# A change to a kernel

A Trainium2 kernel in raw Bass. Each change is traced through the code before it is run; then its result is given, and at the end why.

## The reference

~~~python
import numpy as np
import jax
import jax.numpy as jnp
def _softmax(x, axis=-1):
    return jax.nn.softmax(x, axis=axis)
def _gelu(x):
    return jax.nn.gelu(x, approximate=True)
def _silu(x):
    return jax.nn.silu(x)
def _sigmoid(x):
    return jax.nn.sigmoid(x)
def _layernorm(x, axis=-1, eps=1e-5):
    m = jnp.mean(x, axis=axis, keepdims=True)
    v = jnp.var(x, axis=axis, keepdims=True)
    return (x - m) / jnp.sqrt(v + eps)
def _scatter_add(tgt, idx, src, axis=0):
    return tgt.at[idx].add(src)
def _segment_sum(src, seg, n):
    return jax.ops.segment_sum(src, seg, n)
kernel_name = 'mk_adj_resnorm_d1_adj_64_16c427'
def setup_inputs(seed: int = 0):
    np.random.seed(seed)
    _w = jnp.asarray
    def _rec_inputs():
        import jax
        import jax.numpy as jnp
        _gk = jax.random.key(seed)
        x = -9.806e-05 + 1 * jax.random.normal(jax.random.fold_in(_gk, 1), (8192, 64), jnp.float32)
        _a = jax.random.bernoulli(jax.random.fold_in(_gk, 2), 0.00195312, (8192, 8192))
        _a = jnp.logical_or(_a, jnp.swapaxes(_a, -1, -2))
        _a = jnp.logical_or(_a, jnp.eye(8192, dtype=bool))
        _af = _a.astype(jnp.float32)
        adj = _af
        return x, adj
    x, adj = _rec_inputs()
    def _L0_gnn_setup():
        import jax, jax.numpy as jnp
        import numpy as np
        N, D_IN, D_OUT = (8192, 64, 64)
        MAX_NEIGH = 100
        DECAY = 0.5
        key = jax.random.key(seed)
        k1, k2, k3, k4 = jax.random.split(key, 4)
        stdv = 1.0 / np.sqrt(D_OUT)
        inputs = {'input': jax.random.normal(k1, (N, D_IN), dtype=jnp.float32), 'adj': jax.random.randint(k2, (N, N), 0, 2).astype(jnp.float32), 'weight': jax.random.uniform(k3, (D_IN, D_OUT), minval=-stdv, maxval=stdv, dtype=jnp.float32), 'bias': jax.random.uniform(k4, (D_OUT,), minval=-stdv, maxval=stdv, dtype=jnp.float32)}
        return inputs
    _L0_gnn_all = _L0_gnn_setup()
    _L0_gnn_in = {k: v for k, v in _L0_gnn_all.items() if k in ('weight', 'bias', )}
    del _L0_gnn_all
    return {
        "x": x,
        "adj": adj,
        "L0_gnn_weight": _L0_gnn_in["weight"],
        "L0_gnn_bias": _L0_gnn_in["bias"],
    }
def reference(x, adj, L0_gnn_weight, L0_gnn_bias):
    import jax
    import jax.numpy as jnp
    def _L0_gnn_ref(input, adj, weight, bias):
        import jax, jax.numpy as jnp
        import numpy as np
        N, D_IN, D_OUT = (8192, 64, 64)
        MAX_NEIGH = 100
        DECAY = 0.5
        support = input @ weight
        mask = (adj != 0).astype(support.dtype)
        rank = jnp.cumsum(mask, axis=1)
        deg = rank[:, -1:]
        k = jnp.minimum(deg, float(MAX_NEIGH))
        pos = rank - (deg - k)
        w = mask * jnp.where(pos > 0, DECAY ** (k - pos), 0.0)
        out = w @ support + bias
        return out
    x = _layernorm(x + _L0_gnn_ref(x, adj, L0_gnn_weight, L0_gnn_bias), axis=-1)
    return x
_drawn_inputs = setup_inputs
def setup_inputs(seed=0):
    import zlib
    import numpy as np
    out = dict(_drawn_inputs(seed))
    spreads = {}
    factors = {}
    for name, (base, spread) in spreads.items():
        noise = np.random.default_rng([zlib.crc32(name.encode()), seed]).standard_normal(out[name].shape)
        drawn = base * np.exp(spread * noise) if base else spread * noise
        out[name] = jnp.asarray(drawn.astype(out[name].dtype))
    for name, factor in factors.items():
        out[name] = (out[name] * factor).astype(out[name].dtype)
    return out
~~~

## The kernel

This version passes the check below. Parts that the changes do not touch are left out, as marked.

~~~python
def bass_decayed_graph_layernorm(nc, x_columns, adj_blocks, weight, bias, out):
    from contextlib import ExitStack
    from concourse import mybir
    fp32, bf16, fp16 = mybir.dt.float32, mybir.dt.bfloat16, mybir.dt.float16
    u16, i32 = mybir.dt.uint16, mybir.dt.int32
    ALU = mybir.AluOpType
    ACT = mybir.ActivationFunctionType
    AX = mybir.AxisListType
    P = 128
    D, N = x_columns.shape
    GROUPS, BLOCKS, ROWS = adj_blocks.shape[1], adj_blocks.shape[3], adj_blocks.shape[4]
    CHAINS = 2
    CS = range(CHAINS)
    SLABS = N // (ROWS * CHAINS)
    PAIRS = N // P // 2
    STEPS = SLABS * PAIRS
    BANK = 512
    HALVES = ROWS // BANK
    TILES = ROWS // P
    HI, LO, OVER = 0, 1, 2
    UNITS = 4
    MASKS = 7
# ... lines 23 to 30 stand in the diff
    MAX_NEIGH = 100
    OWN = 128
    START = 255
    SPENT = START - MAX_NEIGH
    ABSENT = OWN + SPENT
    ONE = (134 << 7) - 128
    SMALL = 127 - MAX_NEIGH
    TOP = 14
    BIAS, MANTISSA = 127, 23
    EPS = 1e-5
    HALF = N // 2
# ... lines 42 to 49 stand in the diff
        def sb(name, shape, dt):
            return ctx.enter_context(nc.sbuf_tensor(name, shape, dt))
        def pb(name, shape, dt):
            return ctx.enter_context(nc.psum_tensor(name, shape, dt))
        def sem(name):
# ... lines 55 to 75 stand in the diff
        sup_left = sb("sup_left", [P, CHAINS, PARTS, D], fp16)
        left_unscaled = sb("left_unscaled", [P, D], fp32)
        count_hi = sb("count_hi", [P, P], bf16)
# ... lines 79 to 85 stand in the diff
        halves = [sb(f"halves{c}", [P, TILES, 6], fp32) for c in CS]
        moments = [sb(f"moments{c}", [P, TILES, 2], fp32) for c in CS]
# ... lines 88 to 113 stand in the diff
        x_left_made = sem("x_left_made")
        sup_summed = sem("sup_summed")
        left_summed = sem("left_summed")
        step_kept = sem("step_kept")
        left_kept = sem("left_kept")
        scale_steps = sem("scale_steps")
        largest_found = sem("largest_found")
        turned_made = sem("turned_made")
        scales_spread = sem("scales_spread")
        scales_made = sem("scales_made")
# ... lines 124 to 135 stand in the diff
        left_weighed = sem("left_weighed")
        summed = [sem(f"summed{c}") for c in CS]
        sums_copied = [sem(f"sums_copied{c}") for c in CS]
        turns_made = [sem(f"turns_made{c}") for c in CS]
        norm_steps = [sem(f"norm_steps{c}") for c in CS]
        inverted = [sem(f"inverted{c}") for c in CS]
        stored = [sem(f"stored{c}") for c in CS]
        stored_last = [sem(f"stored_last{c}") for c in CS]
        def number(b, i):
            return 2 * i + (b == HI)
        rounds = []
        for i in range(STEPS):
            rounds += [(LO, i), (HI, i)]
            if i > 0 and i % PAIRS == 0:
                rounds.append((OVER, i // PAIRS - 1))
        rounds.append((OVER, SLABS - 1))
        def chains_of(b, i):
            return (1, 0) if b == LO and i > 1 and i % PAIRS == 1 else (0, 1)
        units = [(c, i, TWO) for i in range(0, STEPS - TWO, TWO) for c in CS]
        units += [(c, i, 1) for i in range(STEPS - TWO, STEPS) for c in CS]
        unit_of = {(c, i + k): (u, k) for u, (c, i, pairs) in enumerate(units) for k in range(pairs)}
        masks_made = [(i + k, c) for c, i, pairs in units for k in range(pairs)]
# ... lines 158 to 168 stand in the diff
        def _(sp):
            def load(u):
                c, i, pairs = units[u]
                if u >= UNITS:
                    c_before, i_before, pairs_before = units[u - UNITS]
                    sp.wait_ge(mask_ready[c_before], i_before + pairs_before)
                g, k = divmod(i, TWO)
# ... lines 176 to 198 stand in the diff
                  .then_inc(stored_last[c], 16)
            for c in CS:
                sp.wait_ge(stored[c], (SLABS - 1) * 16)
                sp.wait_ge(stored_last[c], 16)
        @block.gpsimd
        def _(pool):
            def step(made):
                made.then_inc(const_steps, 1)
            step(pool.memset(count_hi[:, :], 0.0))
            step(pool.memset(count_lo[:, :], 0.0))
# ... lines 209 to 234 stand in the diff
                               base=-D, pattern=[[-1, D]], channel_multiplier=1).then_inc(consts_made, 1)
            pool.memset(ones_f[:, :], 1.0).then_inc(consts_made, 1)
# ... lines 237 to 280 stand in the diff
                    .then_inc(inverted[c], 1)
            def store(slab, c):
# ... lines 283 to 301 stand in the diff
                    if slab > 0 and n == NORM_LAST[c]:
                        store(slab - 1, c)
            for c in CS:
# ... lines 305 to 315 stand in the diff
            act.wait_ge(left_summed, 1)
# ... lines 317 to 323 stand in the diff
                act.activation(wts_left[:, :].bitcast(u16), count[0][:, :], ACT.Relu,
                               bias=shift[:, 1:2], scale=float(OWN)).then_inc(left_weighed, 1)
# ... lines 326 to 335 stand in the diff
            for b, i in rounds:
                if b == OVER:
                    weigh_left(i)
                    continue
                for c in chains_of(b, i):
                    weigh(b, i, c)
                if i == 0 and b == HI:
                    act.wait_ge(scales_made, 1)
# ... lines 344 to 352 stand in the diff
            for c in CS:
                copy_sums(SLABS - 1, c)
        @block.vector
        def _(dve):
            def compare(i, c):
                j, (u, k) = i % MASKS, unit_of[c, i]
# ... lines 359 to 373 stand in the diff
                if i % PAIRS == 0:
                    dve.wait_ge(consts_made, CONSTS)
                    dve.tensor_scalar(of, of, start[WINDOW, 0:1], None, ALU.subtract).then_inc(carried[c], 1)
# ... lines 377 to 414 stand in the diff
            def take_scales():
                dve.wait_ge(scales_spread, 1)
# ... lines 417 to 442 stand in the diff
                for t in range(TILES):
                    now = dve.bn_stats(halves[c][:, t, :], y[c][:, t, :])
                now.then_inc(norm_steps[c], 1)
                dve.wait_ge(norm_steps[c], slab * NORM + STATS)
                for t in range(TILES):
                    now = dve.bn_aggr(moments[c][:, t, :], halves[c][:, t, :])
                now.then_inc(norm_steps[c], 1)
                dve.wait_ge(norm_steps[c], slab * NORM + MOMENTS)
                dve.tensor_scalar(var[c][:, :], moments[c][:, :, 1], EPS, None, ALU.add)\
                   .then_inc(norm_steps[c], 1)
            def norm_last(slab, c):
                dve.wait_ge(norm_steps[c], slab * NORM + VAR)
                dve.tensor_tensor(y[c][:, :, :], y[c][:, :, :],
                                  moments[c][:, :, 0:1].broadcast_to([P, TILES, D]), ALU.subtract)\
                   .then_inc(norm_steps[c], 1)
                dve.wait_ge(norm_steps[c], slab * NORM + CENTRED)
                dve.wait_ge(inverted[c], slab + 1)
# ... lines 460 to 486 stand in the diff
                lower_left(c)
            for i in range(STEPS):
                slab, n = divmod(i, PAIRS)
                wanted = compared_by(min(i + 1, STEPS - 1))
                for c in CS:
                    if i > 1:
# ... lines 493 to 507 stand in the diff
                        norm_first(slab - 1, c)
# ... lines 509 to 517 stand in the diff
                norm_first(SLABS - 1, c)
            for c in CS:
                norm_last(SLABS - 1, c)
        @block.tensor
        def _(pe):
            mm = nc.tensor.matmul
            def halves_of(t):
                return [t[:, h * BANK:(h + 1) * BANK] for h in range(HALVES)]
            def count_pair(b, i, c):
                m = mask[i % MASKS]
                counts = halves_of(count[c])
                if number(b, i) > 0:
                    pe.wait_ge(wts_ready[c], number(b, i))
                if b == LO:
                    if c == 0 and i > 1 and i % PAIRS == 1:
                        pe.wait_ge(left_weighed, i // PAIRS)
                    pe.wait_ge(mask_ready[c], i + 1)
                    for h in range(HALVES):
                        mm(counts[h], count_lo[:, :], m[:, LO, c, h * BANK:(h + 1) * BANK],
                           start=True, stop=False)
                    pe.wait_ge(carried[c], i + 1)
                for h in range(HALVES):
                    now = mm(counts[h], (count_all if b == LO else count_hi)[:, :],
                             m[:, HI, c, h * BANK:(h + 1) * BANK], start=b == HI, stop=True)
# ... lines 542 to 569 stand in the diff
                for h, sums_of in enumerate(halves_of(acc[c])):
# ... lines 571 to 582 stand in the diff
                if b == LO:
                    if n == 0:
                        return [(HI, i - 1)] if i > 0 else []
                    return [] if n == 1 else [(LO, i - 2), (HI, i - 2)] if n == 2 else [(HI, i - 1)]
# ... lines 587 to 607 stand in the diff
                    count_left_over(i)
                    continue
                for c in chains_of(b, i):
                    count_pair(b, i, c)
# ... lines 612 to 631 stand in the diff
    import concourse.bacc as bacc
    import numpy as np
    from concourse import mybir
    from concourse.bass_utils import run_bass_kernel_spmd
    P, GROUP, ROWS = 128, 4, 1024
    x, adj = np.asarray(inputs["x"]), np.asarray(inputs["adj"])
    n = x.shape[0]
    adj_blocks = adj.T.reshape(n // (P * GROUP), GROUP, P, n // ROWS, ROWS)[::-1, ::-1].transpose(3, 0, 2, 1, 4)
    laid_out = {
        "x_columns": x.T,
        "adj_blocks": adj_blocks,
        "weight": np.asarray(inputs["L0_gnn_weight"]),
        "bias": np.asarray(inputs["L0_gnn_bias"]),
# ... lines 645 to 651 left out
    out_shape = (n // ROWS, P, ROWS // P, x.shape[1])
# ... lines 653 to 656 left out
~~~

## The check

Each version is built for the chip and then run in the instruction-level simulator with its race detector on. The run must end, and the outputs must be finite and agree with the reference within bounds. A version can fail by a data race, a semaphore race, a deadlock, NaN or inf, wrong values, a read of memory that it has not written, or a refusal by the build. The simulator fills memory that was never written with NaN and refuses most reads of bytes that still belong to an earlier tile.

## Change 1, to the kernel above

~~~diff
--- before.py
+++ after.py
@@ -23,8 +23,7 @@
     AHEAD = [4, 3, 2, 1]
     TWO = 2
     WINDOW = slice(96, 128)
-    X_LOAD, X_MASK = 20, 28
-    WTS = 6
+    WTS = 3
     TAKE, NORM_FIRST, NORM_LAST = 2, (4, 6), (6, 8)
     PARTS = 2
     assert PARTS * D == P
@@ -42,8 +41,9 @@
     PREP = BANK // D
     PREPS = N // P // PREP
     KEPT = 5
-    CONSTS = 11
-    LEFT = 2 * PAIRS
+    CONSTS = 14
+    LEFT = 2 * PAIRS * CHAINS
+    assert LEFT == P
     ADDED, TURNED, STATS, MOMENTS, VAR, CENTRED, SCALED = range(1, 8)
     NORM = SCALED
     with ExitStack() as ctx:
@@ -55,21 +55,23 @@
             return ctx.enter_context(nc.semaphore(name))
         adj_ring = [sb(f"adj_ring{r}", [P, BLOCKS, ROWS], fp32) for r in range(UNITS)]
         mask = [sb(f"mask{i}", [P, 2, CHAINS, ROWS], bf16) for i in range(MASKS)]
-        left = sb("left", [P, ROWS], bf16)
-        rows = [sb(f"rows{i}", [P, ROWS], bf16) for i in range(2)]
-        wts = [[sb(f"wts{c}_{i}", [P, ROWS], bf16) for i in range(WTS)] for c in CS]
+        mask_rows = [sb(f"mask_rows{i}", [P, ROWS], bf16) for i in range(2)]
+        left_before = [sb(f"left_before{i}", [P, ROWS], bf16) for i in range(2)]
+        wts = [sb(f"wts{i}", [P, 2, CHAINS, ROWS], bf16) for i in range(WTS)]
         wts_left = sb("wts_left", [P, ROWS], bf16)
         x_cols = sb("x_cols", [P, HALF], fp32)
-        x_left = sb("x_left", [P, CHAINS, LEFT], fp32)
-        w_sb = sb("w_sb", [P, D], fp32)
-        largest = sb("largest", [P, PREPS + 1], fp32)
+        x_left = sb("x_left", [P, 2, PAIRS, 2, CHAINS], fp32)
+        w_both = sb("w_both", [P, 2, D], fp32)
+        largest = sb("largest", [P, PREPS], fp32)
         largest_row = sb("largest_row", [P, 1], fp32)
         exponent = sb("exponent", [1, 4], fp32)
-        scales = sb("scales", [P, 3], fp32)
+        scales = sb("scales", [P, 2 + CHAINS], fp32)
         ident = sb("ident", [P, P], fp32)
         both_parts = sb("both_parts", [P, D], fp32)
+        of_half = sb("of_half", [P, CHAINS, D], fp32)
         ones_f = sb("ones_f", [1, P], fp32)
         but_last = sb("but_last", [1, P], fp32)
+        of_chain = sb("of_chain", [1, CHAINS, P], fp32)
         shift = sb("shift", [P, 2], fp32)
         start = sb("start", [P, 1], fp32)
         support = sb("support", [P, PAIRS, 2, PARTS, D], fp16)
@@ -79,7 +81,8 @@
         count_lo = sb("count_lo", [P, P], bf16)
         count_all = sb("count_all", [P, P], bf16)
         count_left = sb("count_left", [P, P], bf16)
-        count_rows = sb("count_rows", [P, P], bf16)
+        count_before = sb("count_before", [P, P], bf16)
+        count_last = [sb(f"count_last{c}", [P, P], bf16) for c in CS]
         bias_sb = sb("bias_sb", [P, 1], fp32)
         sums = [sb(f"sums{c}", [P, ROWS], fp32) for c in CS]
         y = [sb(f"y{c}", [P, TILES, D], fp32) for c in CS]
@@ -88,26 +91,28 @@
         var = [sb(f"var{c}", [P, TILES], fp32) for c in CS]
         inv = [sb(f"inv{c}", [P, TILES], fp32) for c in CS]
         minus_half = sb("minus_half", [P, TILES], fp32)
-        left_adj = sums[1]
         count = [pb(f"count{c}", [P, ROWS], fp32) for c in CS]
         acc = [pb(f"acc{c}", [P, ROWS], fp32) for c in CS]
         prep_bank = [t[:, h * BANK:(h + 1) * BANK] for t in count + acc for h in range(HALVES)]
         kept = [t[:, h * BANK:(h + 1) * BANK] for t in sums for h in range(HALVES)]
         kept.append(y[0][:, :, :].rearrange("p t d -> p (t d)"))
-        left_bank, turned, spread_scales = acc[0][:, 0:D], acc[0][0:1, P:2 * P], acc[0][:, 2 * P:2 * P + 3]
-        prep_steps = [(quarter, b) for first in (0, 1) for b in (LO, HI) for quarter in (first, first + 2)]
+        left_bank, turned = acc[0][:, 0:D], acc[0][0:1, P:2 * P]
+        spread_scales = acc[0][:, 2 * P:2 * P + 2 + CHAINS]
+        prep_steps = [(b, n) for n in range(0, PAIRS // 2, 4) for b in (LO, HI)]
         def of_step(s, part):
-            quarter, b = prep_steps[s]
-            return support[:, quarter * PREP:(quarter + 1) * PREP, b, part, :]
+            b, n = prep_steps[s]
+            return support[:, :, b, part, :].rearrange("p (q n) d -> p q n d", q=2)[:, :, n:n + 4, :]
         def unscaled(s):
-            return (kept[s] if s < KEPT else prep_bank[s]).rearrange("p (t d) -> p t d", d=D)
-        all_scale, up_scale, down_scale = scales[:, 0:1], scales[:, 2:3], scales[:, 1:2]
-        def left_rows(c):
-            return slice(c * LEFT, (c + 1) * LEFT)
+            return (kept[s] if s < KEPT else prep_bank[s]).rearrange("p (n q d) -> p q n d", q=2, d=D)
+        down_scale, up_scale = scales[:, 0:1], scales[:, 1:2]
+        def turned_to(slab, c):
+            return acc[c][:, 0:BANK] if slab < SLABS - 1 else count[1][:, c * BANK:(c + 1) * BANK]
+        def left_scale(c):
+            return scales[:, 2 + c:3 + c]
         const_steps = sem("const_steps")
         consts_made = sem("consts_made")
         tables_made = sem("tables_made")
-        rows_cleared = sem("rows_cleared")
+        w_cleared = sem("w_cleared")
         w_loaded = sem("w_loaded")
         cols_loaded = sem("cols_loaded")
         bias_loaded = sem("bias_loaded")
@@ -124,12 +129,10 @@
         sup_upper = sem("sup_upper")
         sup_lower = sem("sup_lower")
         adj_loaded = [sem(f"adj_loaded{r}") for r in range(UNITS)]
-        left_loaded = sem("left_loaded")
         mask_ready = [sem(f"mask_ready{c}") for c in CS]
-        left_ready = sem("left_ready")
         carried = [sem(f"carried{c}") for c in CS]
-        last_kept = sem("last_kept")
-        row_saved = [sem(f"row_saved{i}") for i in range(MASKS)]
+        mask_rows_saved = [sem(f"mask_rows_saved{i}") for i in range(MASKS)]
+        left_before_saved = [sem(f"left_before_saved{i}") for i in range(WTS)]
         counted = [sem(f"counted{c}") for c in CS]
         wts_ready = [sem(f"wts_ready{c}") for c in CS]
         left_counted = sem("left_counted")
@@ -158,11 +161,8 @@
         def compared_by(i):
             j = min(STEPS, i + AHEAD[min(i // PAIRS, SLABS - 1)]) - 1
             return max(masks_made.index((j, c)) for c in CS) + 1
-        def x_of(slab, c):
-            part, column = divmod((c * SLABS + slab) * ROWS, HALF)
-            return slice(part * D, (part + 1) * D), column
-        def bias_rows(c):
-            return slice((1 - c) * D, (2 - c) * D)
+        def uses(k, i, ring, saved=False):
+            return len([j for j in range(k, i, ring) if not (saved and j % PAIRS == PAIRS - 1)])
         of_groups = adj_blocks.rearrange("s g p b r -> (s g) p b r")
         block = ctx.enter_context(nc.Block())
         @block.sync
@@ -176,23 +176,9 @@
                 sp.dma_start(adj_ring[u % UNITS][:, 0:2 * pairs, :],
                              of_groups[c * SLABS * GROUPS + g, :, 2 * k:2 * (k + pairs), :])\
                   .then_inc(adj_loaded[u % UNITS], 16)
-            def load_left(slab):
-                if slab > 0:
-                    sp.wait_ge(turns_made[1], slab)
-                else:
-                    sp.wait_ge(sup_lower, PREPS)
-                for c in CS:
-                    for k in range(2):
-                        for b, p in ((HI, P - 1), (LO, 0)):
-                            sp.dma_start(left_adj[4 * c + 2 * k + b::8, :],
-                                         adj_blocks[c * SLABS + slab, :, p, 2 * k + b, :])\
-                              .then_inc(left_loaded, 16)
-            sp.dma_start(x_cols[:, :], x_columns.rearrange("d (h n) -> h d n", n=HALF))\
-              .then_inc(cols_loaded, 16)
+            sp.dma_start(x_cols[:, :], x_columns.rearrange("d (h n) -> (d h) n", h=2)).then_inc(cols_loaded, 16)
             for u in range(len(units)):
                 load(u)
-                if u % PAIRS == X_LOAD:
-                    load_left(u // PAIRS)
             for c in CS:
                 sp.wait_ge(norm_steps[c], SLABS * NORM)
                 sp.dma_start(out[c * SLABS + SLABS - 1, :, :, :], y[c][:, :, :])\
@@ -209,26 +195,30 @@
             step(pool.memset(count_all[:, :], -1.0))
             step(pool.memset(ident[:, :], 0.0))
             step(pool.memset(both_parts[:, :], 0.0))
+            step(pool.memset(of_half[:, :, :], 0.0))
             step(pool.memset(but_last[:, :], 1.0))
+            step(pool.memset(of_chain[:, :, :], 0.0))
             step(pool.memset(shift[:, :], -float(OWN * ABSENT)))
             step(pool.memset(start[:, :], 0.0))
-            step(pool.memset(x_left[:, :, :], 0.0))
-            pool.wait_ge(const_steps, 9)
-            for t, later in ((count_hi, 0), (count_lo, 1)):
+            step(pool.memset(x_left[:, :, :, :, :], 0.0))
+            pool.wait_ge(const_steps, 11)
+            for t in (count_hi, count_lo):
                 step(pool.affine_select(out=t[:, :], in_=t[:, :], compare_op=ALU.is_ge, fill=-1.0,
-                                        base=later, pattern=[[1, P]], channel_multiplier=-1))
+                                        base=0, pattern=[[1, P]], channel_multiplier=-1))
             step(pool.affine_select(out=both_parts[:, :], in_=both_parts[:, :], compare_op=ALU.not_equal, fill=1.0,
                                     base=0, pattern=[[-1, D]], channel_multiplier=1))
-            pool.wait_ge(const_steps, 12)
-            for t, later in ((count_hi, 0), (count_lo, 1)):
+            pool.wait_ge(const_steps, 14)
+            for t in (count_hi, count_lo):
                 step(pool.affine_select(out=t[:, :], in_=t[:, :], compare_op=ALU.not_equal,
-                                        fill=float(OWN), base=-later, pattern=[[-1, P]],
-                                        channel_multiplier=1))
-            pool.wait_ge(const_steps, 14)
-            pool.memset(count_hi[:, P - 1:P], 0.0).then_inc(consts_made, 1)
-            pool.memset(count_lo[:, P - 1:P], -1.0 / OWN).then_inc(consts_made, 1)
-            pool.memset(count_all[:, P - 1:P], -1.0 / OWN).then_inc(consts_made, 1)
+                                        fill=float(OWN), base=0, pattern=[[-1, P]], channel_multiplier=1))
+            pool.wait_ge(const_steps, 16)
+            for t in (count_hi, count_lo, count_all):
+                pool.memset(t[:, P - 1:P], -1.0 / OWN).then_inc(consts_made, 1)
             pool.memset(but_last[0:1, P - 1:P], 0.0).then_inc(consts_made, 1)
+            for c in CS:
+                pool.memset(of_chain[0:1, c, c::CHAINS], 1.0).then_inc(consts_made, 1)
+                pool.affine_select(out=of_half[:, c, :], in_=of_half[:, c, :], compare_op=ALU.not_equal, fill=1.0,
+                                   base=-c, pattern=[[-2, D]], channel_multiplier=1).then_inc(consts_made, 1)
             pool.affine_select(out=ident[:, :], in_=ident[:, :], compare_op=ALU.not_equal, fill=1.0,
                                base=0, pattern=[[-1, P]], channel_multiplier=1).then_inc(consts_made, 1)
             pool.affine_select(out=both_parts[:, :], in_=both_parts[:, :], compare_op=ALU.not_equal, fill=1.0,
@@ -237,44 +227,34 @@
             pool.memset(minus_half[:, :], -0.5).then_inc(consts_made, 1)
             pool.affine_select(out=shift[:, 0:1], in_=shift[:, 0:1], compare_op=ALU.not_equal, fill=float(ONE),
                                base=1 - P, pattern=[[0, 1]], channel_multiplier=1).then_inc(consts_made, 1)
+            for c in CS:
+                step(pool.affine_select(out=shift[:, 1:2], in_=shift[:, 1:2], compare_op=ALU.not_equal,
+                                        fill=float(OWN * ((OWN + 1) * START - ABSENT)),
+                                        base=-(4 * (PAIRS - 1) + c), pattern=[[0, 1]], channel_multiplier=1))
+                pool.wait_ge(const_steps, 17 + c)
             pool.affine_select(out=start[:, :], in_=start[:, :], compare_op=ALU.not_equal, fill=float(START),
                                base=1 - P, pattern=[[0, 1]], channel_multiplier=1).then_inc(consts_made, 1)
-            pool.memset(sup_left[:, :, :, :], 0.0).then_inc(consts_made, 1)
-            for t in rows:
-                pool.memset(t[:, :], 0.0).then_inc(rows_cleared, 1)
             pool.wait_ge(consts_made, CONSTS)
             pool.wait_ge(cols_loaded, 16)
-            for c in CS:
-                for h in range(2):
-                    if c + h > 0:
-                        pool.wait_ge(x_left_made, 2 * c + h)
-                    pool.tensor_copy(x_left[h * D:(h + 1) * D, c, h * PAIRS:(h + 1) * PAIRS]
-                                     .rearrange("d (k a) -> d k a", a=2),
-                                     x_cols[h * D:(h + 1) * D, :]
-                                     .rearrange("d (k a) -> d k a", a=2 * P)[:, :, ::2 * P - 1])\
-                        .then_inc(x_left_made, 1)
-            pool.wait_ge(x_left_made, 4)
-            step(pool.memset(count_left[:, :], 0.0))
-            step(pool.memset(count_rows[:, :], 0.0))
-            steps = 16
-            pool.wait_ge(const_steps, steps)
+            for h in range(2):
+                for b in (HI, LO):
+                    column = (1 - b) * P + P - 1
+                    pool.tensor_copy(x_left[:, h, h * PAIRS // 2:(h + 1) * PAIRS // 2, b, :],
+                                     x_cols[:, column::2 * P].rearrange("p (k c) -> p k c", c=1)
+                                     .broadcast_to([P, PAIRS // 2, CHAINS])).then_inc(x_left_made, 1)
+            for t in [count_left, count_before] + count_last:
+                step(pool.memset(t[:, :], 0.0))
+            pool.wait_ge(const_steps, 22)
             def fill(at, value, base, pattern):
-                step(pool.affine_select(out=at, in_=at, compare_op=ALU.not_equal, fill=value,
-                                        base=base, pattern=pattern, channel_multiplier=1))
-            for c in CS:
-                own = count_left[:, left_rows(c)].rearrange("p (k a) -> p k a", a=4)
-                by_pair = count_rows[:, left_rows(c)].rearrange("p (k a) -> p k a", a=2)
-                for at, value, base, pattern in (
-                        (own, OWN + 1.0, 5 - P - 4 * c, [[8, GROUPS], [1, 4]]),
-                        (own[:, 1:GROUPS, 0], 1.0, 8 - P - 4 * c, [[8, GROUPS - 1]]),
-                        (own[:, :, 2], 1.0, 6 - P - 4 * c, [[8, GROUPS]]),
-                        (by_pair[:, :, 1], -1.0, 2 - LEFT - c, [[2, PAIRS]]),
-                        (by_pair[:, 1:PAIRS, 0], -1.0, 2 - LEFT - c, [[2, PAIRS - 1]]),
-                        (by_pair[:, 0:1, 0], 1.0, -(95 + 32 * c), [[0, 1]])):
-                    fill(at, value, base, pattern)
-                    steps += 1
-                    pool.wait_ge(const_steps, steps)
-            pool.memset(minus_half[:, :], -0.5).then_inc(tables_made, 1)
+                return pool.affine_select(out=at, in_=at, compare_op=ALU.not_equal, fill=value,
+                                          base=base, pattern=pattern, channel_multiplier=1)
+            of_pair = count_before.rearrange("p (k b c) -> p k b c", b=2, c=CHAINS)
+            step(fill(of_pair[:, 0:PAIRS - 1, HI, :], OWN + 1.0, -4 - 2 * LO, [[-4, PAIRS - 1], [-1, CHAINS]]))
+            pool.wait_ge(const_steps, 23)
+            fill(of_pair[:, 1:PAIRS, LO, :], 1.0, -4, [[-4, PAIRS - 1], [-1, CHAINS]]).then_inc(tables_made, 1)
+            fill(count_left[:, :], float(OWN), 0, [[-1, P]]).then_inc(tables_made, 1)
+            for c in CS:
+                fill(count_last[c][:, 2 * LO + c:2 * LO + c + 1], 1.0, 1 - P, [[0, 1]]).then_inc(tables_made, 1)
             def invert(slab, c):
                 pool.wait_ge(norm_steps[c], slab * NORM + VAR)
                 pool.tensor_tensor(inv[c][:, :], var[c][:, :], minus_half[:, :], ALU.pow)\
@@ -283,19 +263,28 @@
                 pool.wait_ge(norm_steps[c], slab * NORM + SCALED)
                 pool.dma_start(out[c * SLABS + slab, :, :, :], y[c][:, :, :])\
                     .then_inc(stored[c], 16)
-            def save_row(i):
+            def at_pair(t, n):
+                k = PAIRS - 1 - n
+                return t[4 * k:4 * k + 4, :]
+            def save_mask_rows(i):
                 slab, n = divmod(i, PAIRS)
                 if n == 0 and slab >= 2:
                     pool.wait_ge(left_counted, slab - 1)
-                if i == 0:
-                    pool.wait_ge(rows_cleared, 2)
                 for c in CS:
                     pool.wait_ge(carried[c], i + 1)
-                pool.dma_start(rows[slab % 2][CHAINS * n:CHAINS * (n + 1), :],
-                               mask[i % MASKS][P - 1:P, HI, :, :]).then_inc(row_saved[i % MASKS], 16)
+                pool.dma_start(at_pair(mask_rows[slab % 2], n), mask[i % MASKS][P - 1:P, :, :, :])\
+                    .then_inc(mask_rows_saved[i % MASKS], 16)
+            def save_left_before(i):
+                slab, n = divmod(i, PAIRS)
+                for c in CS:
+                    pool.wait_ge(wts_ready[c], number(HI, i) + 1)
+                pool.dma_start(at_pair(left_before[slab % 2], n), wts[i % WTS][P - 1:P, :, :, :])\
+                    .then_inc(left_before_saved[i % WTS], 16)
             for i in range(STEPS):
                 slab, n = divmod(i, PAIRS)
-                save_row(i)
+                save_mask_rows(i)
+                if n > 0:
+                    save_left_before(i - 1)
                 for c in CS:
                     if slab > 0 and n == NORM_FIRST[c]:
                         invert(slab - 1, c)
@@ -305,11 +294,10 @@
                 invert(SLABS - 1, c)
         @block.scalar
         def _(act):
+            act.wait_ge(w_cleared, 1)
             for h in range(2):
-                act.dma_start(w_sb[h * D:(h + 1) * D, :], weight).then_inc(w_loaded, 16)
-            for h in range(2):
-                act.dma_start(bias_sb[h * D:(h + 1) * D, :], bias.rearrange("(d a) -> d a", a=1))\
-                   .then_inc(bias_loaded, 16)
+                act.dma_start(w_both[h::2, 1 - h, :], weight).then_inc(w_loaded, 16)
+            act.dma_start(bias_sb[D:P, :], bias.rearrange("(d a) -> d a", a=1)).then_inc(bias_loaded, 16)
             for s in range(KEPT):
                 act.wait_ge(sup_summed, s + 1)
                 act.activation(kept[s], prep_bank[s], ACT.Copy).then_inc(step_kept, 1)
@@ -317,7 +305,9 @@
             act.activation(left_unscaled[:, :], left_bank, ACT.Copy).then_inc(left_kept, 1)
             def weigh(b, i, c):
                 act.wait_ge(counted[c], number(b, i) + 1)
-                act.activation(wts[c][number(b, i) % WTS][:, :].bitcast(u16), count[c][:, :], ACT.Relu,
+                if b == LO and i >= WTS and uses(i % WTS, i, WTS, True):
+                    act.wait_ge(left_before_saved[i % WTS], 16 * uses(i % WTS, i, WTS, True))
+                act.activation(wts[i % WTS][:, b, c, :].bitcast(u16), count[c][:, :], ACT.Relu,
                                bias=shift[:, 0:1], scale=float(OWN)).then_inc(wts_ready[c], 1)
             def weigh_left(slab):
                 act.wait_ge(left_counted, slab + 1)
@@ -326,10 +316,9 @@
             def copy_sums(slab, c):
                 act.wait_ge(summed[c], slab + 1)
                 if slab == 0:
-                    act.wait_ge(bias_loaded, 32)
-                of = bias_rows(c)
-                act.activation(sums[c][of, :], acc[c][of, :], ACT.Identity, bias=bias_sb[of, 0:1],
-                               scale=scales[of, 1:2]).then_inc(sums_copied[c], 1)
+                    act.wait_ge(bias_loaded, 16)
+                act.activation(sums[c][D:P, :], acc[c][D:P, :], ACT.Identity, bias=bias_sb[D:P, 0:1],
+                               scale=down_scale[D:P, :]).then_inc(sums_copied[c], 1)
             def make_upper(s):
                 act.activation(of_step(s, 0), unscaled(s), ACT.Copy, scale=up_scale).then_inc(sup_upper, 1)
             act.wait_ge(consts_made, CONSTS)
@@ -344,9 +333,8 @@
                     for s in range(PREPS):
                         make_upper(s)
                     for c in CS:
-                        of = left_rows(c)
-                        act.activation(sup_left[of, c, 0, :], left_unscaled[of, :], ACT.Copy,
-                                       scale=scales[of, 0:1]).then_inc(sup_upper, 1)
+                        act.activation(sup_left[:, c, 0, :], left_unscaled[:, :], ACT.Copy,
+                                       scale=left_scale(c)).then_inc(sup_upper, 1)
                 if b == LO and i > 1 and i % PAIRS == 1:
                     for c in CS:
                         copy_sums(i // PAIRS - 1, c)
@@ -359,15 +347,10 @@
                 if i >= MASKS:
                     for d in CS:
                         dve.wait_ge(counted[d], number(HI, i - MASKS) + 1)
-                    dve.wait_ge(row_saved[j], (i // MASKS) * 16)
+                    dve.wait_ge(mask_rows_saved[j], (i // MASKS) * 16)
                 dve.wait_ge(adj_loaded[u % UNITS], (u // UNITS + 1) * 16)
                 dve.tensor_scalar(mask[j][:, :, c, :], adj_ring[u % UNITS][:, 2 * k:2 * k + 2, :],
                                   0.0, None, ALU.not_equal).then_inc(mask_ready[c], 1)
-            def compare_left(slab):
-                dve.wait_ge(left_loaded, (slab + 1) * 128)
-                if slab > 0:
-                    dve.wait_ge(left_counted, slab)
-                dve.tensor_scalar(left[:, :], left_adj[:, :], 0.0, None, ALU.not_equal).then_inc(left_ready, 1)
             def carry(i, c):
                 of = mask[i % MASKS][WINDOW, HI, c, :]
                 dve.wait_ge(mask_ready[c], i + 1)
@@ -377,38 +360,28 @@
                 else:
                     e = number(LO, i - 1)
                     dve.wait_ge(wts_ready[c], e + 1)
-                    dve.tensor_tensor(of, of, wts[c][e % WTS][WINDOW, :], ALU.subtract).then_inc(carried[c], 1)
-            def keep_last(slab, c):
-                e = number(LO, (slab + 1) * PAIRS - 1)
-                dve.wait_ge(wts_ready[c], e + 1)
-                dve.wait_ge(rows_cleared, 2)
-                dve.tensor_copy(rows[slab % 2][64 + 32 * c:96 + 32 * c, :], wts[c][e % WTS][WINDOW, :])\
-                   .then_inc(last_kept, 1)
+                    dve.tensor_tensor(of, of, wts[(i - 1) % WTS][WINDOW, LO, c, :], ALU.subtract).then_inc(carried[c], 1)
             def find_largest(s):
                 if s < KEPT:
                     dve.wait_ge(step_kept, s + 1)
                 else:
                     dve.wait_ge(sup_summed, s + 1)
-                dve.tensor_reduce(largest[:, s:s + 1], unscaled(s), AX.XY, ALU.max,
-                                  apply_absolute_value=True).then_inc(scale_steps, 1)
-            def find_largest_left():
-                dve.wait_ge(left_kept, 1)
-                dve.tensor_reduce(largest[:, PREPS:PREPS + 1], left_unscaled[:, :], AX.X, ALU.max,
+                dve.tensor_reduce(largest[:, s:s + 1], kept[s] if s < KEPT else prep_bank[s], AX.X, ALU.max,
                                   apply_absolute_value=True).then_inc(scale_steps, 1)
             def find_scales():
-                dve.wait_ge(scale_steps, PREPS + 1)
+                dve.wait_ge(scale_steps, PREPS)
                 dve.tensor_reduce(largest_row[:, :], largest[:, :], AX.X, ALU.max).then_inc(largest_found, 1)
                 dve.wait_ge(turned_made, 1)
                 dve.tensor_reduce(exponent[:, 0:1], turned, AX.X, ALU.max).then_inc(scale_steps, 1)
-                dve.wait_ge(scale_steps, PREPS + 2)
+                dve.wait_ge(scale_steps, PREPS + 1)
                 bits = exponent[:, :].bitcast(i32)
                 dve.tensor_scalar(bits[:, 1:2], bits[:, 0:1], 255 << MANTISSA, None, ALU.bitwise_and)\
                    .then_inc(scale_steps, 1)
-                dve.wait_ge(scale_steps, PREPS + 3)
+                dve.wait_ge(scale_steps, PREPS + 2)
                 least = TOP << MANTISSA
                 dve.tensor_scalar(bits[:, 3:4], bits[:, 1:2], float(least), float((SMALL - TOP) << MANTISSA),
                                   ALU.max, ALU.add).then_inc(scale_steps, 1)
-                dve.wait_ge(scale_steps, PREPS + 4)
+                dve.wait_ge(scale_steps, PREPS + 3)
                 dve.tensor_scalar(bits[:, 2:3], bits[:, 3:4], -1.0,
                                   float((2 * BIAS + SMALL) << MANTISSA), ALU.mult, ALU.add)\
                    .then_inc(scale_steps, 1)
@@ -417,26 +390,25 @@
                 dve.tensor_copy(scales[:, :], spread_scales).then_inc(scales_made, 1)
             def lower(s):
                 dve.wait_ge(sup_upper, s + 1)
-                dve.scalar_tensor_tensor(out=of_step(s, 1), in0=unscaled(s), scalar=up_scale,
-                                         in1=of_step(s, 0), op0=ALU.mult, op1=ALU.subtract)\
-                   .then_inc(sup_lower, 1)
+                for q in range(2):
+                    now = dve.scalar_tensor_tensor(out=of_step(s, 1)[:, q, :, :], in0=unscaled(s)[:, q, :, :],
+                                                   scalar=up_scale, in1=of_step(s, 0)[:, q, :, :],
+                                                   op0=ALU.mult, op1=ALU.subtract)
+                now.then_inc(sup_lower, 1)
             def lower_left(c):
-                of = left_rows(c)
                 dve.wait_ge(sup_upper, PREPS + 1 + c)
-                dve.scalar_tensor_tensor(out=sup_left[of, c, 1, :], in0=left_unscaled[of, :],
-                                         scalar=scales[of, 0:1], in1=sup_left[of, c, 0, :],
+                dve.scalar_tensor_tensor(out=sup_left[:, c, 1, :], in0=left_unscaled[:, :],
+                                         scalar=left_scale(c), in1=sup_left[:, c, 0, :],
                                          op0=ALU.mult, op1=ALU.subtract).then_inc(sup_lower, 1)
-            def add_x(slab, c):
-                of, column = x_of(slab, c)
+            def copy_sums(slab, c):
                 dve.wait_ge(summed[c], slab + 1)
-                dve.scalar_tensor_tensor(out=sums[c][of, :], in0=acc[c][of, :], scalar=scales[of, 1:2],
-                                         in1=x_cols[of, column:column + ROWS], op0=ALU.mult, op1=ALU.add)\
+                dve.tensor_scalar(sums[c][0:D, :], acc[c][0:D, :], down_scale[0:D, :], None, ALU.mult)\
                    .then_inc(norm_steps[c], 1)
             def take_turned(slab, c):
                 dve.wait_ge(turns_made[c], slab + 1)
                 if slab > 0:
                     dve.wait_ge(stored[c], slab * 16)
-                dve.tensor_copy(y[c][:, :, :], acc[c][:, 0:BANK].rearrange("p (t d) -> p t d", d=D))\
+                dve.tensor_copy(y[c][:, :, :], turned_to(slab, c).rearrange("p (t d) -> p t d", d=D))\
                    .then_inc(norm_steps[c], 1)
             def norm_first(slab, c):
                 dve.wait_ge(norm_steps[c], slab * NORM + TURNED)
@@ -460,27 +432,29 @@
                 dve.tensor_tensor(y[c][:, :, :], y[c][:, :, :],
                                   inv[c][:, :].rearrange("p (t a) -> p t a", a=1).broadcast_to([P, TILES, D]),
                                   ALU.mult).then_inc(norm_steps[c], 1)
+            dve.memset(w_both[:, :, :], 0.0).then_inc(w_cleared, 1)
             done = 0
             def compare_upto(wanted):
                 nonlocal done
                 while done < wanted:
                     compare(*masks_made[done])
                     done += 1
+            for s in range(2):
+                find_largest(s)
             compare_upto(2)
-            for s in range(4):
+            for s in range(2, KEPT):
                 find_largest(s)
             compare_upto(3)
             for c in CS:
                 carry(0, c)
+            find_largest(KEPT)
             compare_upto(4)
-            for s in range(4, PREPS):
+            for s in range(KEPT + 1, PREPS):
                 find_largest(s)
-            find_largest_left()
             find_scales()
             for c in CS:
                 carry(1, c)
             take_scales()
-            compare_upto(6)
             for s in range(PREPS):
                 lower(s)
             for c in CS:
@@ -493,15 +467,10 @@
                         carry(i, c)
                     if c == 0:
                         compare_upto(min(wanted, done + (wanted - done) // 2))
-                if slab > 0 and n == 0:
-                    for c in CS:
-                        keep_last(slab - 1, c)
                 compare_upto(wanted)
-                if n == X_MASK:
-                    compare_left(slab)
                 for c in CS:
                     if slab > 0 and n == 1:
-                        add_x(slab - 1, c)
+                        copy_sums(slab - 1, c)
                     if slab > 0 and n == TAKE:
                         take_turned(slab - 1, c)
                     if slab > 0 and n == NORM_FIRST[c]:
@@ -509,9 +478,7 @@
                     if slab > 0 and n == NORM_LAST[c]:
                         norm_last(slab - 1, c)
             for c in CS:
-                keep_last(SLABS - 1, c)
-            for c in CS:
-                add_x(SLABS - 1, c)
+                copy_sums(SLABS - 1, c)
             for c in CS:
                 take_turned(SLABS - 1, c)
             for c in CS:
@@ -542,28 +509,32 @@
                 now.then_inc(counted[c], 1)
             def count_left_over(slab):
                 pe.wait_ge(wts_ready[0], number(HI, min((slab + 1) * PAIRS, STEPS - 1)) + 1)
-                pe.wait_ge(tables_made, 1)
-                pe.wait_ge(left_ready, slab + 1)
-                pe.wait_ge(last_kept, CHAINS * (slab + 1))
+                pe.wait_ge(tables_made, 2 + CHAINS)
+                last = (slab + 1) * PAIRS - 1
+                pe.wait_ge(wts_ready[1], number(HI, last) + 1)
                 for k in range(MASKS):
-                    pe.wait_ge(row_saved[k], len(range(k, (slab + 1) * PAIRS, MASKS)) * 16)
-                for h, counts in enumerate(halves_of(count[0])):
-                    mm(counts, count_left[:, :], left[:, h * BANK:(h + 1) * BANK], start=True, stop=False)
-                for h, counts in enumerate(halves_of(count[0])):
-                    now = mm(counts, count_rows[:, :], rows[slab % 2][:, h * BANK:(h + 1) * BANK],
-                             start=False, stop=True)
+                    pe.wait_ge(mask_rows_saved[k], uses(k, last + 1, MASKS) * 16)
+                for k in range(WTS):
+                    pe.wait_ge(left_before_saved[k], uses(k, last, WTS, True) * 16)
+                for table, moved in ((count_left, mask_rows[slab % 2]), (count_before, left_before[slab % 2])):
+                    for h, counts in enumerate(halves_of(count[0])):
+                        mm(counts, table[:, :], moved[:, h * BANK:(h + 1) * BANK],
+                           start=table is count_left, stop=False)
+                for c in CS:
+                    for h, counts in enumerate(halves_of(count[0])):
+                        now = mm(counts, count_last[c][:, :], wts[last % WTS][:, HI, c, h * BANK:(h + 1) * BANK],
+                                 start=False, stop=c == CHAINS - 1)
                 now.then_inc(left_counted, 1)
             def add_up(b, i, c):
                 slab, n = divmod(i, PAIRS)
-                e = number(b, i)
                 if i == 0:
                     pe.wait_ge(sup_lower, PREPS + CHAINS)
-                pe.wait_ge(wts_ready[c], e + 1)
+                pe.wait_ge(wts_ready[c], number(b, i) + 1)
                 if b == LO and n == 0 and slab > 0:
                     pe.wait_ge(norm_steps[c], (slab - 1) * NORM + TURNED)
                 for h, sums_of in enumerate(halves_of(acc[c])):
                     mm(sums_of, support[:, n, b, :, :].rearrange("p s d -> p (s d)"),
-                       wts[c][e % WTS][:, h * BANK:(h + 1) * BANK],
+                       wts[i % WTS][:, b, c, h * BANK:(h + 1) * BANK],
                        start=b == LO and n == 0, stop=False, skip_group_check=True)
             def add_up_left(slab, c):
                 pe.wait_ge(left_weighed, slab + 1)
@@ -571,12 +542,19 @@
                     now = mm(sums_of, sup_left[:, c, :, :].rearrange("p s d -> p (s d)"),
                              wts_left[:, h * BANK:(h + 1) * BANK], start=False, stop=True, skip_group_check=True)
                 now.then_inc(summed[c], 1)
+            def turn_x(slab, c):
+                for t in range(TILES):
+                    column = slab * ROWS + t * P
+                    mm(turned_to(slab, c)[:, t * D:(t + 1) * D], x_cols[:, column:column + P], of_half[:, c, :],
+                       start=True, stop=False, skip_group_check=True)
             def turn_sums(slab, c):
                 pe.wait_ge(sums_copied[c], slab + 1)
                 pe.wait_ge(norm_steps[c], slab * NORM + ADDED)
+                if slab < SLABS - 1:
+                    turn_x(slab, c)
                 for t in range(TILES):
-                    now = mm(acc[c][:, t * D:(t + 1) * D], sums[c][:, t * P:(t + 1) * P], both_parts[:, :],
-                             start=True, stop=True)
+                    now = mm(turned_to(slab, c)[:, t * D:(t + 1) * D], sums[c][:, t * P:(t + 1) * P],
+                             both_parts[:, :], start=False, stop=True, skip_group_check=True)
                 now.then_inc(turns_made[c], 1)
             def added_after(b, i):
                 n = i % PAIRS
@@ -587,21 +565,18 @@
                 return [] if n < 2 else [(LO, i - 1), (HI, i - 1), (LO, i)] if n == 2 else [(LO, i)]
             pe.wait_ge(w_loaded, 32)
             pe.wait_ge(cols_loaded, 16)
-            for s in range(0, PREPS, 2):
-                for t in range(PREP):
-                    for now in (s, s + 1):
-                        quarter, b = prep_steps[now]
-                        part, tile = divmod(N // P - 1 - 2 * (quarter * PREP + t) - b, HALF // P)
-                        part = slice(part * D, (part + 1) * D)
-                        column = tile * P + (1 if b == LO else 0)
-                        last = mm(prep_bank[now][:, t * D:(t + 1) * D], x_cols[part, column:column + P],
-                                  w_sb[part, :], start=True, stop=True)
-                        if t == PREP - 1:
-                            last.then_inc(sup_summed, 1)
+            for s, (b, n) in enumerate(prep_steps):
+                for t in range(4):
+                    column = HALF - (2 * (n + t) + b + 1) * P
+                    now = mm(prep_bank[s][:, t * P:(t + 1) * P], x_cols[:, column:column + P],
+                             w_both[:, :, :].rearrange("p q d -> p (q d)"), start=True, stop=True)
+                now.then_inc(sup_summed, 1)
             pe.wait_ge(x_left_made, 4)
             pe.wait_ge(step_kept, KEPT)
-            mm(left_bank, x_left[:, :, :].rearrange("p c k -> p (c k)"), w_sb[:, :], start=True, stop=True)\
-                .then_inc(left_summed, 1)
+            for h in range(2):
+                now = mm(left_bank, x_left[:, h, :, :, :].rearrange("p k b c -> p (k b c)"), w_both[:, 1 - h, :],
+                         start=h == 0, stop=h == 1)
+            now.then_inc(left_summed, 1)
             pe.wait_ge(consts_made, CONSTS)
             for b, i in rounds:
                 if b == OVER:
@@ -612,20 +587,26 @@
                     for of in added_after(b, i):
                         add_up(*of, c)
                 if (b, i) == (LO, 0):
+                    pe.wait_ge(left_kept, 1)
                     pe.wait_ge(largest_found, 1)
                     nc.tensor.transpose(turned, largest_row[:, :], ident[:, :]).then_inc(turned_made, 1)
                 if (b, i) == (HI, 0):
-                    pe.wait_ge(scale_steps, PREPS + 5)
-                    mm(spread_scales[:, 0:2], ones_f[:, :], exponent[:, 2:4], start=True, stop=True)
-                    mm(spread_scales[:, 2:3], but_last[:, :], exponent[:, 2:3], start=True, stop=True)\
+                    pe.wait_ge(scale_steps, PREPS + 4)
+                    mm(spread_scales[:, 0:1], ones_f[:, :], exponent[:, 3:4], start=True, stop=True)
+                    for c in CS:
+                        mm(spread_scales[:, 2 + c:3 + c], of_chain[:, c, :], exponent[:, 2:3], start=True, stop=True)
+                    mm(spread_scales[:, 1:2], but_last[:, :], exponent[:, 2:3], start=True, stop=True)\
                         .then_inc(scales_spread, 1)
                 if i > 1 and i % PAIRS == 1:
                     for c in CS:
                         (add_up_left if b == LO else turn_sums)(i // PAIRS - 1, c)
             for c in CS:
                 add_up(HI, STEPS - 1, c)
+            pe.wait_ge(wts_ready[1], number(HI, STEPS - 1) + 1)
+            turn_x(SLABS - 1, 0)
             for c in CS:
                 add_up_left(SLABS - 1, c)
+            turn_x(SLABS - 1, 1)
             for c in CS:
                 turn_sums(SLABS - 1, c)
 def kernel(**inputs):
~~~

### Trace

1. Hunks in order.
 - `WTS` 6→3, `CONSTS` 11→14, `LEFT` = 128.
 - Buffers: `wts` becomes 3 × [P,2,2,1024]. `mask_rows` and `left_before` replace `left` and `rows`. `x_left`, `w_both`, `of_half`, `of_chain`, `count_before` and `count_last` are new or reshaped.
 - Views: `of_step`, `unscaled`, `turned_to`.
 - Semaphores: `w_cleared`, `mask_rows_saved`, `left_before_saved`. `rows_cleared`, `left_loaded`, `left_ready` and `last_kept` go.
 - Sync: `x_cols` becomes (d h) rows; `load_left` goes.
 - Pool: new tables, `save_mask_rows`, `save_left_before`.
 - ACT: loads into `w_both`, new `weigh` wait, `copy_sums` on rows 64–127.
 - DVE: `w_both` memset, `copy_sums` on rows 0–63, `compare_left` and `keep_last` removed.
 - PE: new prep, new `count_left_over`, `turn_x` before `turn_sums`.

2. Space per partition. `adj_ring` 65536, `mask` 57344, the two row pairs 8192, `wts` 24576, `wts_left` 2048, `x_cols` 16384, `support` 16384, `sums` 8192, `y` 4096 give 202752. The small tensors, padded to 32 bytes, add about 8320: `x_left` 1024, `of_chain` 1024, seven count tables 1792, the rest smaller. The total is near 211072, against about 208 KiB. It fits.

3. Constants. The memsets before the first wait are `count_hi`, `count_lo`, `count_all`, `ident`, `both_parts`, `of_half`, `but_last`, `of_chain`, `shift`, `start`, `x_left`: 11. Three selects make 14, two more make 16, and `shift` makes 17 and 18. `count_left`, `count_before` and two `count_last` make 22, then 23. `consts_made`: 3 tables, `but_last`, 4 from the chain loop, then `ident`, `both_parts`, `ones_f`, `minus_half`, `shift`, `start` = 14. `tables_made` = 1+1+2 = 4 = 2+CHAINS. All counts agree.

4. Does prep pick the right nodes? Partition 2d+h holds half h. `w_both[h::2, 1 - h, :]` leaves slot q nonzero only for half 1−q. With b=0, n=0 the column is 4096−128=3968, so q=0 gives node tile 63 and q=1 gives tile 31, which is pair 16. `w_cleared` orders the memset before the DMAs, and PE waits `w_loaded` 32. Correct.

5. Left-over layout. `at_pair` puts pair n at rows 4k..4k+3, k=31−n, in order 2b+c. `x_left` flattens to the same index: for HI, k=31, the column is 255+256·15=4095 of half 1, node 8191. HI needs 129 times the previous pair's LO carry, at input row 4k+6+c; the select base −6 matches. LO needs the same pair's HI carry, row 4k+c, for k≥1. The k=0 case comes from `count_last`. The n=0 start lies in `shift` at row 124+c. The arithmetic is sound.

6. Ring of 3: can `weigh(LO, 3, c)` overwrite bytes in use? It waits `left_before_saved[0]` at 16 × `uses(0,3,3,True)` = 16, so save 0 is complete. In a middle trip, i=34, slot 1 excludes j=31 from the count, matching that the save is skipped there. PE issues `add_up` of pair i−3 before the count that allows the write; matmuls complete in program order. The DVE carry of i−2 is behind `carried`. Closed.

7. Who writes each row of `left_before`? The only writer is `save_left_before`, called as `if n > 0: save_left_before(i - 1)`. At n=1 it saves pair 0 to rows 124–127. At n=16 it saves pair 15 to rows 64–67. At n=31 it saves pair 30, k=1, rows 4–7. At n=0 of the next slab nothing is saved. Pair 31, rows 0–3, is never written, in either of the two buffers.

8. Does anything clear those rows? The memset over `rows`, with `rows_cleared`, is deleted, and none names `left_before`. `mask_rows` needs none, since `save_mask_rows` runs for all 32 pairs and covers rows 0–127.

9. Does PE read rows 0–3? `mm(counts, table[:, :], moved[:, h * BANK:(h + 1) * BANK], ...)` contracts all 128 partitions of `left_before[0]`. `count_before` is zero in rows 0–3, since its fills start at rows 4 and 6. Real finite bytes would vanish, but the check fills unwritten memory with NaN, and 0 × NaN is NaN in every output. The waits `left_before_saved` count existing saves only and cover no such bytes. This occurs at the first OVER round, after (HI, 32), on every schedule.

10. `turn_x` then `turn_sums`. For each t of 8, `turn_x` writes 64 columns of one bank with `start=True`. The Trainium skill's PSUM page says each such start clears the written bits of the whole 2 KiB bank on the quadrants it writes. After t=7 only columns 448–511 have bits set. The `start=False` matmuls of `turn_sums` then overwrite columns 0–447 rather than add, so x is lost from 7 of 8 row tiles. `skip_group_check=True` silences only a group check. This is a second, finite fault, reached after the left-over matmul of slab 0.

11. Remaining orders. `take_turned` follows `turns_made`. `turn_x(SLABS - 1, 0)` enters `count[1]` after the last `wts_ready[1]`. `left_kept` guards the bank shared by `left_bank` and `turned`. PSUM reads by ACT and DVE in `copy_sums` use rows 64–127 and 0–63, different quadrants, which the PSUM page allows. `mask_rows` and `left_before` reuse at slab 2 waits `left_counted` 1 on the pool queue. No race appears.

12. Forecast. The first certain fault is the read of `left_before` rows 0–3, never written, at slab 0's left-over count. It may be reported as a NaN, since that is how unwritten memory shows itself. The lost x sums would follow as wrong values if the run got that far.

Verdict before the run: it reads memory that it has not written, or goes out of bounds (chance of passing: 4 in 100).

### Result

The version read memory that it had not written, or went out of bounds.

~~~text
RuntimeError: Attempt to read data for sbuf tensor left_before0 (id: 19) accessed memory that's partially uninitialized
~~~

## Trying a fix

Steps 7 to 9 found it: `left_before0` is `left_before[0]`, the partly uninitialized part is rows 0–3, and the reader is the `count_before` matmul. Both buffers need those rows zeroed before PE reads them. The patch also mends step 10's lost sums.

~~~diff
--- before.py
+++ after.py
@@ -256,4 +256,6 @@
             for c in CS:
                 fill(count_last[c][:, 2 * LO + c:2 * LO + c + 1], 1.0, 1 - P, [[0, 1]]).then_inc(tables_made, 1)
+            for t in left_before:
+                pool.memset(t[0:4, :], 0.0).then_inc(tables_made, 1)
             def invert(slab, c):
                 pool.wait_ge(norm_steps[c], slab * NORM + VAR)
@@ -510,5 +512,5 @@
             def count_left_over(slab):
                 pe.wait_ge(wts_ready[0], number(HI, min((slab + 1) * PAIRS, STEPS - 1)) + 1)
-                pe.wait_ge(tables_made, 2 + CHAINS)
+                pe.wait_ge(tables_made, 2 + CHAINS + len(left_before))
                 last = (slab + 1) * PAIRS - 1
                 pe.wait_ge(wts_ready[1], number(HI, last) + 1)
@@ -543,15 +545,13 @@
                              wts_left[:, h * BANK:(h + 1) * BANK], start=False, stop=True, skip_group_check=True)
                 now.then_inc(summed[c], 1)
-            def turn_x(slab, c):
-                for t in range(TILES):
-                    column = slab * ROWS + t * P
-                    mm(turned_to(slab, c)[:, t * D:(t + 1) * D], x_cols[:, column:column + P], of_half[:, c, :],
-                       start=True, stop=False, skip_group_check=True)
+            def turn_x(slab, c, t):
+                column = slab * ROWS + t * P
+                mm(turned_to(slab, c)[:, t * D:(t + 1) * D], x_cols[:, column:column + P], of_half[:, c, :],
+                   start=True, stop=False, skip_group_check=True)
             def turn_sums(slab, c):
                 pe.wait_ge(sums_copied[c], slab + 1)
                 pe.wait_ge(norm_steps[c], slab * NORM + ADDED)
-                if slab < SLABS - 1:
-                    turn_x(slab, c)
                 for t in range(TILES):
+                    turn_x(slab, c, t)
                     now = mm(turned_to(slab, c)[:, t * D:(t + 1) * D], sums[c][:, t * P:(t + 1) * P],
                              both_parts[:, :], start=False, stop=True, skip_group_check=True)
@@ -604,8 +604,6 @@
                 add_up(HI, STEPS - 1, c)
             pe.wait_ge(wts_ready[1], number(HI, STEPS - 1) + 1)
-            turn_x(SLABS - 1, 0)
             for c in CS:
                 add_up_left(SLABS - 1, c)
-            turn_x(SLABS - 1, 1)
             for c in CS:
                 turn_sums(SLABS - 1, c)
~~~

Pool zeroes rows 0–3 of both buffers, and `tables_made` now reaches 6, which PE awaits. The saves write rows 4–127, so nothing overlaps and no space is added. Each x matmul is followed at once by its sum, before the next start clears the bank's bits. The last slab gives up its early x matmuls, but its wait on `wts_ready[1]` stays. What remains is a hidden race or value fault in the many rewritten tables. Chance of passing: 83 in 100.

The patched version passed the check.

The run confirms that zeroing rows 0–3 of both buffers, with `tables_made` awaited at 6, cures the refused read; the patched version was not run on a chip. The interleaving of `turn_x` with the sums passed only together with that hunk, so the run does not prove step 10's fault separately. It gives up the last slab's early x matmuls: chain 0's were issued ahead of both final `add_up_left` calls, and chain 1's after them, ahead of `turn_sums`.

## Why change 1 failed

The deciding rule is the checker's, as the message shows: every byte of a matmul's operand has to have been written, whatever weight it meets. Before the change, `rows` met it even apart from its memset: `save_row` wrote rows 0–63 and `keep_last` rows 64–127, and PE awaited both before its count.

On a chip (not run), finite stale bytes times zero would vanish, while a NaN or infinite bf16 pattern would spoil the counts. What SBUF holds there is not known here, so harm is possible but not settled.

The second fault is step 10's, which no run showed by itself. By the Trainium skill's PSUM page, a start clears the bits of the bank but not its data, so a column slice keeps its value and loses only the ability to be added to. Before the change each slice took a single matmul, so a cleared bit cost nothing.

The trace in hindsight. The forecast was right. Step 7 decided it, by listing the rows each `save_left_before` call writes; steps 8 and 9 hold too, ruling out a clearing memset and finding the full 128-row read. The result settles step 12's doubt over the form: the checker refused the read itself before any NaN was reported.

To carry over. When a matmul reads a buffer that is filled in pieces, list the rows that its writers cover, with their guards, against every row the matmul contracts, because zero weights do not excuse unwritten rows. When a bank gains accumulation over column slices, check which `start` flags clear the bits of slices already written.
